# A change to a kernel

A Trainium2 kernel in raw Bass. Each change is traced through the code before it is run; then its result is given, and at the end why.

## The kernel

This version passes the check below. Parts that the changes do not touch are left out, as marked.

~~~python
from contextlib import ExitStack
import concourse.bass as bass
from concourse import mybir
ALU = mybir.AluOpType
ACT = mybir.ActivationFunctionType
AX = mybir.AxisListType
F32 = mybir.dt.float32
F16 = mybir.dt.float16
P = 128
LN_EPS = 1e-5
TOPK_EPS = 1e-20
ACT_SCALE = 64.0
W_SCALE = 64.0
HID_SCALE = 4.0
def flamingo_gated_layer(nc, x, ctx_kv, g_xattn, g_ffn, W, b, gamma, beta,
                         gate_w, w_gate, w_up, w_down, ws_gate, ws_up, ws_down, out):
    B, S, H = x.shape
    V = ctx_kv.shape[1]
    E, _, D = w_gate.shape
    assert S == P and H == P and D == 2 * P
    T = 4
    G = B // T
    TH = T * H
    TV = T * V
    NE = E + 1
    C = D // P
    UNITS = C * NE
    NBUF = 3
    UBUF = 3
    LAG = 2
    assert NE % NBUF == 0 and UNITS % UBUF == 0
    with ExitStack() as stack:
        def sb(name, shape, dt=F32):
            return stack.enter_context(nc.sbuf_tensor(name, shape, dt))
        def ps(name, shape):
            return stack.enter_context(nc.psum_tensor(name, shape, F32))
        def sem(name):
            return stack.enter_context(nc.semaphore(name))
        ident = sb("ident", [P, P])
        w_rows = sb("w_rows", [P, 2 * H])
        w_ctx_T = sb("w_ctx_T", [P, H])
        w_qry_T = sb("w_qry_T", [P, H])
        gain = sb("gain", [P, TH])
        shift = sb("shift", [P, TH])
        g_raw = sb("g_raw", [P, 2])
        g_tanh = sb("g_tanh", [P, 2])
        ffn_gain = sb("ffn_gain", [P, 1])
        first_code = sb("first_code", [P, T, E])
        w_f32 = sb("w_f32", [P, NE, 3, D])
        w_hi = sb("w_hi", [P, NE, 3, D], F16)
        w_lo = sb("w_lo", [P, NE, 3, D], F16)
        gw_f32 = sb("gw_f32", [P, E])
# ... lines 53 to 61 stand in the diff
        mean_x = sb("mean_x", [P, B])
        half_diff = sb("half_diff", [P, B])
        sq_sum = sb("sq_sum", [P, B])
        var_x = sb("var_x", [P, B])
        rstd_x = sb("rstd_x", [P, B])
# ... lines 67 to 81 stand in the diff
        x1 = sb("x1", [P, TH])
        hn = sb("hn", [P, TH])
        logit = sb("logit", [P, T, E])
        top = sb("top", [P, T])
        code = sb("code", [P, T, E])
        best = sb("best", [P, T])
        one1 = sb("one1", [P, T, E])
        logit2 = sb("logit2", [P, T, E])
# ... lines 90 to 95 stand in the diff
        sum_two = sb("sum_two", [P, T])
        weight = sb("weight", [P, T, E])
        silu = sb("silu", [P, UBUF, TH])
        hid = sb("hid", [P, UBUF, TH])
        hid_hi = sb("hid_hi", [P, NBUF, C, TH], F16)
        hid_lo = sb("hid_lo", [P, NBUF, C, TH], F16)
        gate_ps = [ps(f"gate_ps{c}", [P, TH]) for c in range(C)]
        up_ps = [ps(f"up_ps{c}", [P, TH]) for c in range(C)]
# ... lines 104 to 121 stand in the diff
        rstd_ready = sem("rstd_ready")
        xn_ready = sem("xn_ready")
        xT_in_ps = sem("xT_in_ps")
        ctxT_in_ps = sem("ctxT_in_ps")
# ... lines 126 to 135 stand in the diff
        proj_in_ps = sem("proj_in_ps")
        pn_ready = sem("pn_ready")
        x1_ready = sem("x1_ready")
        hn_ready = sem("hn_ready")
        hT_in_ps = sem("hT_in_ps")
        hT_hi_ready = sem("hT_hi_ready")
        hT_lo_ready = sem("hT_lo_ready")
        logit_in_ps = sem("logit_in_ps")
        logit_read = sem("logit_read")
        below_ready = sem("below_ready")
        expo_ready = sem("expo_ready")
        gate_in_ps = sem("gate_in_ps")
        up_in_ps = sem("up_in_ps")
        silu_ready = sem("silu_ready")
        hid_ready = sem("hid_ready")
        hid_hi_ready = sem("hid_hi_ready")
        hid_lo_ready = sem("hid_lo_ready")
        y_in_ps = sem("y_in_ps")
        y_added = sem("y_added")
        stored = sem("stored")
        x_d = x.rearrange("b p h -> p b h")
        out_d = out.rearrange("b p h -> p b h")
# ... lines 158 to 207 stand in the diff
            def rstd_pow(a, n):
                power(rstd[:, :], var_eps[:, :], T, norm_count(a, n))
            def shifted(a):
                pool.tensor_tensor(xs[:, :], x_all[:, bass.ts(a, TH)], shift[:, :], ALU.add).then_inc(pool_step, 1)
            def residual(a):
# ... lines 213 to 234 stand in the diff
            def body(g, last=False):
# ... lines 236 to 250 stand in the diff
            with pool.Fori(0, G - 1) as g:
                body(g)
# ... lines 253 to 297 stand in the diff
                act.wait_ge(gate_in_ps, u + 1)
                if not isinstance(u, int) or u >= UBUF:
                    act.wait_ge(hid_ready, u - UBUF + 1)
                act.activation(silu[:, b, :], gate_ps[c][:, :], ACT.Silu,
                               scale=1.0 / (ACT_SCALE * W_SCALE)).then_inc(silu_ready, 1)
            def hid_high(g, k, c):
                s = NE * g + k
                u = C * s + c
# ... lines 306 to 322 stand in the diff
            silu_unit(0, 1, 0)
            hid_high(0, 0, 1)
            silu_unit(0, 1, 1)
            hid_high(0, 1, 0)
            def body(g, last=False):
                for k in range(LAG, NE if last else NE + LAG):
                    silu_unit(g, k, 0)
# ... lines 330 to 346 stand in the diff
                body(g)
            body(G - 1, last=True)
        @block.vector
        def _(dve):
            chain = {"base": 0, "n": 0}
            def link(ins):
                chain["n"] += 1
                ins.then_inc(dve_step, 1)
                dve.wait_ge(dve_step, chain["base"] + chain["n"])
            def norm_stats(src, n, mean, var, scale=1.0):
                for t in range(n):
                    ins = dve.bn_stats(stats[:, t, :], src(t))
                link(ins)
                m_even, m_odd = stats[:, 0:n, 1], stats[:, 0:n, 4]
                m2, diff, sq = mean2[:, 0:n], half_diff[:, 0:n], sq_sum[:, 0:n]
                dve.tensor_tensor(m2, m_even, m_odd, ALU.add)
                dve.tensor_tensor(diff, m_even, m_odd, ALU.subtract)
                link(dve.tensor_tensor(sq, stats[:, 0:n, 2], stats[:, 0:n, 5], ALU.add))
                dve.tensor_scalar(mean, m2, 0.5, None, ALU.mult)
                link(dve.tensor_tensor(diff, diff, diff, ALU.mult))
                link(dve.scalar_tensor_tensor(out=sq, in0=diff, scalar=H / 4, in1=sq,
                                              op0=ALU.mult, op1=ALU.add))
                dve.tensor_scalar(var, sq, 1.0 / (H * scale * scale),
                                  LN_EPS / (scale * scale), ALU.mult, ALU.add).then_inc(var_ready, 1)
            def normalise(dst, src, mean, rstd):
                for t in range(T):
                    ins = dve.tensor_scalar(dst[:, tile_cols(t)], src(t), mean(t), rstd(t),
                                            ALU.subtract, ALU.mult)
                return ins
            def x_tile(a):
                return lambda t: x_all[:, bass.ds(a * TH + t * H, H)]
# ... lines 378 to 407 stand in the diff
                normalise(pn, proj_tile, column(mean), column(rstd)).then_inc(pn_ready, 1)
            def stats_x1(a):
                dve.wait_ge(x1_ready, a + 1)
                norm_stats(x1_tile, T, mean[:, :], var_eps[:, :], ACT_SCALE)
            def norm_x1(a):
                dve.wait_ge(rstd_ready, norm_count(a, 1))
                if not (isinstance(a, int) and a == 0):
                    dve.wait_ge(hT_in_ps, a)
                normalise(hn, x1_tile, column(mean), column(rstd)).then_inc(hn_ready, 1)
            def hT_low(a):
                dve.wait_ge(hT_hi_ready, a + 1)
                cols = bass.ts(a, TH)
                dve.tensor_tensor(hT_lo[:, cols], bank_a[:, :], hT_hi[:, cols],
                                  ALU.subtract).then_inc(hT_lo_ready, 1)
            def over(v):
                return v[:, :].unsqueeze(2).to_broadcast([P, T, E])
            def route_pick_first(a):
                dve.wait_ge(logit_in_ps, a + 1)
                dve.tensor_scalar(logit[:, :, :], bank_b[:, 0:T * E].rearrange("p (t e) -> p t e", e=E),
                                  1.0 / (ACT_SCALE * W_SCALE), None, ALU.mult).then_inc(logit_read, 1)
                dve.wait_ge(logit_read, a + 1)
                link(dve.tensor_reduce(top[:, :], logit[:, :, :], AX.X, ALU.max))
                dve.tensor_tensor(below_top[:, :, :], logit[:, :, :], over(top),
                                  ALU.subtract).then_inc(below_ready, 1)
                link(dve.tensor_tensor(code[:, :, :], logit[:, :, :], over(top), ALU.is_ge))
                link(dve.tensor_tensor(code[:, :, :], code[:, :, :], first_code[:, :, :], ALU.mult))
                link(dve.tensor_reduce(best[:, :], code[:, :, :], AX.X, ALU.max))
                link(dve.tensor_tensor(one1[:, :, :], first_code[:, :, :], over(best), ALU.is_equal))
            def route_pick_second():
                link(dve.scalar_tensor_tensor(out=logit2[:, :, :], in0=one1[:, :, :], scalar=-1e30,
                                              in1=logit[:, :, :], op0=ALU.mult, op1=ALU.add))
                link(dve.tensor_reduce(top[:, :], logit2[:, :, :], AX.X, ALU.max))
                link(dve.tensor_tensor(code[:, :, :], logit2[:, :, :], over(top), ALU.is_ge))
                link(dve.tensor_tensor(code[:, :, :], code[:, :, :], first_code[:, :, :], ALU.mult))
                link(dve.tensor_reduce(best[:, :], code[:, :, :], AX.X, ALU.max))
                link(dve.tensor_tensor(one2[:, :, :], first_code[:, :, :], over(best), ALU.is_equal))
                link(dve.tensor_tensor(picked[:, :, :], one1[:, :, :], one2[:, :, :], ALU.add))
            def route_weights(a):
                dve.wait_ge(expo_ready, a + 1)
                dve.tensor_reduce(sum_all[:, :], expo[:, :, :], AX.X, ALU.add)
                link(dve.tensor_tensor(chosen[:, :, :], expo[:, :, :], picked[:, :, :], ALU.mult))
                link(dve.tensor_reduce(sum_two[:, :], chosen[:, :, :], AX.X, ALU.add))
                link(dve.scalar_tensor_tensor(out=sum_two[:, :], in0=sum_all[:, :], scalar=TOPK_EPS,
                                              in1=sum_two[:, :], op0=ALU.mult, op1=ALU.add))
                link(dve.reciprocal(sum_two[:, :], sum_two[:, :]))
                link(dve.tensor_scalar(sum_two[:, :], sum_two[:, :], ffn_gain[:, 0:1], None, ALU.mult))
                link(dve.tensor_tensor(weight[:, :, :], chosen[:, :, :], over(sum_two), ALU.mult))
            def hid_unit(g, k, c):
                u = C * (NE * g + k) + c
                b = (C * k + c) % UBUF
                dve.wait_ge(up_in_ps, u + 1)
                dve.wait_ge(silu_ready, u + 1)
                if not isinstance(u, int) or u >= UBUF:
                    dve.wait_ge(hid_lo_ready, u - UBUF + 1)
                dve.scalar_tensor_tensor(out=hid[:, b, :], in0=up_ps[c][:, :],
                                         scalar=HID_SCALE / (ACT_SCALE * W_SCALE), in1=silu[:, b, :],
                                         op0=ALU.mult, op1=ALU.mult).then_inc(hid_ready, 1)
            def add_y(g, k):
                s = NE * g + k
                dve.wait_ge(y_in_ps, 1 + s + 1)
                dve.wait_ge(y_added, 1 + s)
                if k == 0:
                    ins = dve.scalar_tensor_tensor(out=x_all[:, bass.ts(g, TH)], in0=y_ps[0][:, :],
                                                   scalar=ffn_gain[:, 0:1], in1=x1[:, :], op0=ALU.mult, op1=ALU.add)
                else:
                    for t in range(T):
                        xt = x_tile(g)(t)
                        ins = dve.scalar_tensor_tensor(out=xt, in0=y_ps[k % 2][:, tile_cols(t)],
# ... lines 476 to 555 stand in the diff
                assert chain["n"] == per_body, chain["n"]
            chain["base"], chain["n"] = before + (G - 1) * per_body, 0
            body(G - 1, last=True)
        @block.tensor
# ... lines 560 to 600 stand in the diff
                for t in range(T):
                    ins = pe.transpose(bank_a[:, tile_cols(t)], hn[:, tile_cols(t)], ident[:, :])
                ins.then_inc(hT_in_ps, 1)
            def route_logits(a):
                pe.wait_ge(hT_lo_ready, a + 1)
                for t in range(T):
                    cols = bass.ds(a * TH + t * S, S)
                    o = bank_b[:, tile_cols(t, E)]
                    pe.matmul(o, hT_hi[:, cols], gw_hi[:, :], start=True, stop=False)
                    pe.matmul(o, hT_hi[:, cols], gw_lo[:, :], start=False, stop=False)
                    ins = pe.matmul(o, hT_lo[:, cols], gw_hi[:, :], start=False, stop=True)
                ins.then_inc(logit_in_ps, 1)
            def gate_up(g, k, c):
                s = NE * g + k
                u = C * s + c
                cols = bass.ts(g + k // NE, TH)
                if k == NE and c == 0:
                    pe.wait_ge(hT_lo_ready, g + 2)
                for part, bank, free, done in ((0, gate_ps[c], silu_ready, gate_in_ps),
                                               (1, up_ps[c], hid_ready, up_in_ps)):
                    wh, wl = parts(part, k % NE)
                    if not isinstance(u, int) or u >= C:
                        pe.wait_ge(free, u - 1)
                    pe.matmul(bank[:, :], wh[:, c:D:C], hT_hi[:, cols], start=True, stop=False)
                    pe.matmul(bank[:, :], wh[:, c:D:C], hT_lo[:, cols], start=False, stop=False)
                    pe.matmul(bank[:, :], wl[:, c:D:C], hT_hi[:, cols], start=False,
                              stop=True).then_inc(done, 1)
            def down(g, k):
                s = NE * g + k
                wh, wl = parts(2, k)
                o = y_ps[k % 2]
                pe.wait_ge(hid_lo_ready, C * (s + 1))
                pe.wait_ge(y_added, 1 + (s if k == 0 else s - 1))
                for t in range(T):
                    for c in range(C):
                        hh = hid_hi[:, k % NBUF, c, tile_cols(t)]
                        hl = hid_lo[:, k % NBUF, c, tile_cols(t)]
                        pe.matmul(o[:, tile_cols(t)], hh, wh[:, tile_cols(c, P)], start=(c == 0), stop=False)
                        pe.matmul(o[:, tile_cols(t)], hh, wl[:, tile_cols(c, P)], start=False, stop=False)
                        ins = pe.matmul(o[:, tile_cols(t)], hl, wh[:, tile_cols(c, P)], start=False,
# ... lines 641 to 680 stand in the diff
            body(G - 1, last=True)
_INS = ["x", "ctx_1024", "g_xattn", "g_ffn", "L0_xattn_W", "L0_xattn_b", "L0_xattn_gamma", "L0_xattn_beta",
        "L0_ffn_gate_w", "L0_ffn_w_gate", "L0_ffn_w_up", "L0_ffn_w_down", "L0_ffn_ws_gate", "L0_ffn_ws_up",
        "L0_ffn_ws_down"]
def kernel(**inputs):
    import numpy as _np
    import concourse.bacc as _bacc
# ... lines 688 to 700 left out
~~~

## The check

Each version is built for the chip and then run in the instruction-level simulator with its race detector on. The run must end, and the outputs must be finite and agree with the reference within bounds. A version can fail by a data race, a semaphore race, a deadlock, NaN or inf, wrong values, a read of memory that it has not written, or a refusal by the build. The simulator fills memory that was never written with NaN and refuses most reads of bytes that still belong to an earlier tile.

## Change 1, to the kernel above

~~~diff
--- before.py
+++ after.py
@@ -53,9 +53,12 @@
         gw_hi = sb("gw_hi", [P, E], F16)
         gw_lo = sb("gw_lo", [P, E], F16)
         x_all = sb("x_all", [P, B * H])
+        expd = sb("expd", [P, B * V])
+        expd_sum = sb("expd_sum", [P, B])
+        query_W = sb("query_W", [P, B * H])
+        ctxW = sb("ctxW", [V + 1, B * H])
         hT_hi = sb("hT_hi", [P, B * S], F16)
         hT_lo = sb("hT_lo", [P, B * S], F16)
-        ctx_in = sb("ctx_in", [V, T, H])
         stats = sb("stats", [P, B, 6])
         mean2 = sb("mean2", [P, B])
         mean = sb("mean", [P, T])
@@ -67,15 +70,15 @@
         var_eps = sb("var_eps", [P, T])
         rstd = sb("rstd", [P, T])
         minus_half = sb("minus_half", [P, B])
+        ctx_in = sb("ctx_in", [V, T, H])
         xn = sb("xn", [P, TH])
         qT = sb("qT", [P, TH])
         cT = sb("cT", [P, TV])
         neg_max = sb("neg_max", [P, T])
         attn = sb("attn", [P, T, V])
-        attn_sum = sb("attn_sum", [P, T])
         attn_rec = sb("attn_rec", [P, T])
         attnT = sb("attnT", [V + 1, TH])
-        ctxW = sb("ctxW", [V + 1, TH])
+        proj = sb("proj", [P, TH])
         pn = sb("pn", [P, TH])
         pg = sb("pg", [P, TH])
         xs = sb("xs", [P, TH])
@@ -90,6 +93,7 @@
         one2 = sb("one2", [P, T, E])
         picked = sb("picked", [P, T, E])
         below_top = sb("below_top", [P, T, E])
+        euler = sb("euler", [P, T, E])
         expo = sb("expo", [P, T, E])
         chosen = sb("chosen", [P, T, E])
         sum_all = sb("sum_all", [P, T])
@@ -104,18 +108,23 @@
         y_ps = [ps(f"y_ps{i}", [P, TH]) for i in range(2)]
         bank_a = ps("bank_a", [P, 512])
         bank_b = ps("bank_b", [P, 512])
-        x_in = sem("x_in")
-        x_rest_in = sem("x_rest_in")
+        score_ps, ctxW_ps, query_ps, w_T_ps = y_ps[0], y_ps[1], gate_ps[0], up_ps[0]
+        x_parts = [(0, T), (T, 4 * T), (4 * T, B)]
+        x_in = [sem(f"x_in{i}") for i in range(len(x_parts))]
         ctx_landed = sem("ctx_landed")
         small_in = sem("small_in")
+        N_SMALL = 5 + 2 * T
         w_chunks = [(0, 1), (1, 3), (3, 6), (6, 9)]
         w_in = [sem(f"w_in{i}") for i in range(len(w_chunks))]
         ident_ready = sem("ident_ready")
         consts_ready = sem("consts_ready")
         tanh_ready = sem("tanh_ready")
         gain_ready = sem("gain_ready")
+        w_scaled = sem("w_scaled")
         w_hi_ready = sem("w_hi_ready")
         w_lo_ready = sem("w_lo_ready")
+        gw_hi_ready = sem("gw_hi_ready")
+        gw_ready = sem("gw_ready")
         dve_step = sem("dve_step")
         pool_step = sem("pool_step")
         var_ready = sem("var_ready")
@@ -126,10 +135,12 @@
         qT_ready = sem("qT_ready")
         cT_ready = sem("cT_ready")
         score_in_ps = sem("score_in_ps")
+        query_in_ps = sem("query_in_ps")
         ctxW_in_ps = sem("ctxW_in_ps")
         max_ready = sem("max_ready")
+        exp_ready = sem("exp_ready")
+        query_ready = sem("query_ready")
         ctxW_ready = sem("ctxW_ready")
-        exp_ready = sem("exp_ready")
         attn_ready = sem("attn_ready")
         attnT_in_ps = sem("attnT_in_ps")
         attnT_ready = sem("attnT_ready")
@@ -158,50 +169,61 @@
         ctx_d = ctx_kv.rearrange("b v h -> v b h")
         x_v = x_all[:, :].rearrange("p (b h) -> p b h", h=H)
         block = stack.enter_context(nc.Block())
+        NX = len(x_parts)
         def norm_count(a, n):
-            return n + 2 if isinstance(a, int) and a == 0 else 2 * a + n + 3
+            return NX + 2 * a + n + 1
+        def is_first(a):
+            return isinstance(a, int) and a == 0
         def tile_cols(t, n=H):
             return slice(t * n, (t + 1) * n)
         def parts(t, e):
             return w_hi[:, e, t, :], w_lo[:, e, t, :]
         @block.sync
         def _(sp):
-            sp.dma_start(x_v[:, 0:T, :], x_d[:, 0:T, :]).then_inc(x_in, 16)
+            def load_x(n):
+                lo, hi = x_parts[n]
+                sp.dma_start(x_v[:, lo:hi, :], x_d[:, lo:hi, :]).then_inc(x_in[n], 16)
+            def load_weights(n):
+                lo, hi = w_chunks[n]
+                if lo == 0:
+                    loads = ((0, ws_gate), (1, ws_up), (2, ws_down.rearrange("(p c) h -> p (c h)", c=C)))
+                    for part, src in loads:
+                        sp.dma_start(w_f32[:, 0, part, :], src).then_inc(w_in[n], 16)
+                    return
+                loads = ((0, w_gate, "e h d -> h e d"), (1, w_up, "e h d -> h e d"),
+                         (2, w_down, "e (p c) h -> p e (c h)"))
+                for part, src, order in loads:
+                    sizes = {"c": C} if part == 2 else {}
+                    sp.dma_start(w_f32[:, lo:hi, part, :],
+                                 src[lo - 1:hi - 1].rearrange(order, **sizes)).then_inc(w_in[n], 16)
+            load_x(0)
             sp.dma_start(ctx_in[:, :, :], ctx_d[:, 0:T, :]).then_inc(ctx_landed, 16)
-            sp.dma_start(w_rows[:, :], W).then_inc(small_in, 16)
-            sp.dma_start(g_raw[:, 0:1], g_xattn.partition_broadcast(P)).then_inc(small_in, 16)
-            sp.dma_start(g_raw[:, 1:2], g_ffn.partition_broadcast(P)).then_inc(small_in, 16)
-            sp.dma_start(gw_f32[:, :], gate_w).then_inc(small_in, 16)
-            for t in range(T):
-                sp.dma_start(gain[:, tile_cols(t)], gamma.partition_broadcast(P)).then_inc(small_in, 16)
-                sp.dma_start(shift[:, tile_cols(t)], beta.partition_broadcast(P)).then_inc(small_in, 16)
-                sp.dma_start(ctxW[V:V + 1, tile_cols(t)], b.unsqueeze(0)).then_inc(small_in, 16)
-            sp.dma_start(x_v[:, T:B, :], x_d[:, T:B, :]).then_inc(x_rest_in, 16)
-            def load_ctx(a):
+            load_x(1)
+            load_x(2)
+            for n in range(len(w_chunks)):
+                load_weights(n)
+            with sp.Fori(1, G) as a:
                 sp.wait_ge(ctxT_in_ps, a)
                 sp.dma_start(ctx_in[:, :, :], ctx_d[:, bass.ts(a, T), :]).then_inc(ctx_landed, 16)
             def store(g):
                 sp.wait_ge(y_added, 1 + NE * (g + 1))
                 sp.dma_start(out_d[:, bass.ts(g, T), :], x_v[:, bass.ts(g, T), :]).then_inc(stored, 16)
-            load_ctx(1)
-            with sp.Fori(0, G - 2) as g:
-                load_ctx(g + 2)
+            with sp.Fori(0, G) as g:
                 store(g)
-            store(G - 2)
-            store(G - 1)
             sp.wait_ge(stored, 16 * G)
         @block.gpsimd
         def _(pool):
             pool.memset(ident[:, :], 0.0).then_inc(pool_step, 1)
+            pool.memset(minus_half[:, :], -0.5).then_inc(consts_ready, 1)
+            pool.wait_ge(pool_step, 1)
+            pool.affine_select(out=ident[:, :], in_=ident[:, :], compare_op=ALU.not_equal, fill=1.0,
+                               base=0, pattern=[[-1, P]], channel_multiplier=1).then_inc(ident_ready, 1)
+            pool.memset(attnT[:, :], 1.0).then_inc(consts_ready, 1)
             for e in range(E):
                 last = pool.memset(first_code[:, :, e:e + 1], float(E - e))
             last.then_inc(consts_ready, 1)
-            pool.memset(minus_half[:, :], -0.5).then_inc(consts_ready, 1)
-            pool.memset(attnT[:, :], 1.0).then_inc(consts_ready, 1)
-            pool.wait_ge(consts_ready, 3)
-            pool.wait_ge(pool_step, 1)
-            pool.affine_select(out=ident[:, :], in_=ident[:, :], compare_op=ALU.not_equal, fill=1.0,
-                               base=0, pattern=[[-1, P]], channel_multiplier=1).then_inc(ident_ready, 1)
+            pool.memset(euler[:, :, :], 2.718281828459045).then_inc(consts_ready, 1)
+            pool.wait_ge(consts_ready, 4)
             def power(dst, src, n, count):
                 pool.wait_ge(var_ready, count)
                 pool.tensor_tensor(dst, src, minus_half[:, 0:n], ALU.pow).then_inc(rstd_ready, 1)
@@ -213,22 +235,43 @@
                 pool.wait_ge(pn_ready, a + 1)
                 pool.tensor_tensor(pg[:, :], pn[:, :], gain[:, :], ALU.mult).then_inc(pool_step, 1)
                 pool.wait_ge(pool_step, 3 + 2 * a)
-                if not (isinstance(a, int) and a == 0):
+                if not is_first(a):
                     pool.wait_ge(y_added, 1 + NE * (a - 1) + 1)
                 pool.tensor_tensor(x1[:, :], xs[:, :], pg[:, :], ALU.add).then_inc(x1_ready, 1)
+            def route_exp(a):
+                pool.wait_ge(below_ready, a + 1)
+                pool.tensor_tensor(expo[:, :, :], euler[:, :, :], below_top[:, :, :], ALU.pow).then_inc(expo_ready, 1)
             def hid_low(g, k, c):
                 s = NE * g + k
                 u = C * s + c
                 pool.wait_ge(hid_hi_ready, u + 1)
                 pool.tensor_tensor(hid_lo[:, k % NBUF, c, :], hid[:, (C * k + c) % UBUF, :],
                                    hid_hi[:, k % NBUF, c, :], ALU.subtract).then_inc(hid_lo_ready, 1)
-            power(rstd_x[:, 0:T], var_x[:, 0:T], T, 1)
+            def scale_weights(e):
+                for n, (lo, _) in enumerate(w_chunks):
+                    if e == lo:
+                        pool.wait_ge(w_in[n], 48)
+                flat = w_f32[:, e, :, :].rearrange("p a d -> p (a d)")
+                pool.tensor_scalar(flat, flat, W_SCALE, 1.0, ALU.mult, ALU.mult).then_inc(w_scaled, 1)
+            def weight_low(e):
+                pool.wait_ge(w_hi_ready, e + 1)
+                pool.tensor_tensor(w_lo[:, e, :, :].rearrange("p a d -> p (a d)"),
+                                   w_f32[:, e, :, :].rearrange("p a d -> p (a d)"),
+                                   w_hi[:, e, :, :].rearrange("p a d -> p (a d)"),
+                                   ALU.subtract).then_inc(w_lo_ready, 1)
+            for n, (lo, hi) in enumerate(x_parts):
+                power(rstd_x[:, lo:hi], var_x[:, lo:hi], hi - lo, n + 1)
             pool.wait_ge(gain_ready, 2)
             shifted(0)
+            scale_weights(0)
+            for e in range(1, NE):
+                scale_weights(e)
+                weight_low(e - 1)
+            weight_low(NE - 1)
             rstd_pow(0, 0)
             residual(0)
             rstd_pow(0, 1)
-            power(rstd_x[:, T:B], var_x[:, T:B], B - T, 4)
+            route_exp(0)
             hid_low(0, 0, 0)
             hid_low(0, 0, 1)
             hid_low(0, 1, 0)
@@ -236,15 +279,17 @@
                 for k in range(LAG, NE if last else NE + LAG):
                     hid_low(g, k - 1, 1)
                     if not last:
-                        if k == 6:
+                        if k == 5:
                             rstd_pow(g + 1, 0)
                         if k == 7:
                             rstd_pow(g + 1, 1)
+                        if k == 10:
+                            route_exp(g + 1)
                     hid_low(g, k, 0)
                     if not last:
-                        if k == 4:
+                        if k == 3:
                             shifted(g + 1)
-                        if k == 6:
+                        if k == 5:
                             residual(g + 1)
                 if last:
                     hid_low(g, NE - 1, 1)
@@ -253,45 +298,52 @@
             body(G - 1, last=True)
         @block.scalar
         def _(act):
-            for n, (lo, hi) in enumerate(w_chunks):
-                if lo == 0:
-                    act.dma_start(w_f32[:, 0, 0, :], ws_gate).then_inc(w_in[n], 16)
-                    act.dma_start(w_f32[:, 0, 1, :], ws_up).then_inc(w_in[n], 16)
-                    act.dma_start(w_f32[:, 0, 2, :],
-                                  ws_down.rearrange("(p c) h -> p (c h)", c=C)).then_inc(w_in[n], 16)
-                else:
-                    act.dma_start(w_f32[:, lo:hi, 0, :],
-                                  w_gate[lo - 1:hi - 1].rearrange("e h d -> h e d")).then_inc(w_in[n], 16)
-                    act.dma_start(w_f32[:, lo:hi, 1, :],
-                                  w_up[lo - 1:hi - 1].rearrange("e h d -> h e d")).then_inc(w_in[n], 16)
-                    act.dma_start(w_f32[:, lo:hi, 2, :],
-                                  w_down[lo - 1:hi - 1].rearrange("e (p c) h -> p e (c h)", c=C)).then_inc(w_in[n], 16)
-            act.wait_ge(small_in, 16 * (4 + 3 * T))
+            act.dma_start(w_rows[:, :], W).then_inc(small_in, 16)
+            act.dma_start(g_raw[:, 0:1], g_xattn.partition_broadcast(P)).then_inc(small_in, 16)
+            act.dma_start(g_raw[:, 1:2], g_ffn.partition_broadcast(P)).then_inc(small_in, 16)
+            act.dma_start(gw_f32[:, :], gate_w).then_inc(small_in, 16)
+            for t in range(T):
+                act.dma_start(gain[:, tile_cols(t)], gamma.partition_broadcast(P)).then_inc(small_in, 16)
+                act.dma_start(shift[:, tile_cols(t)], beta.partition_broadcast(P)).then_inc(small_in, 16)
+            act.dma_start(ctxW[V:V + 1, :].rearrange("o (b h) -> o b h", h=H),
+                          b.unsqueeze(0).unsqueeze(0).to_broadcast([1, B, H])).then_inc(small_in, 16)
+            act.wait_ge(small_in, 16 * N_SMALL)
             act.activation(g_tanh[:, :], g_raw[:, :], ACT.Tanh).then_inc(tanh_ready, 1)
-            def evac_T(a):
+            act.mul(gw_hi[:, :], gw_f32[:, :], W_SCALE).then_inc(gw_hi_ready, 1)
+            def evac_qT(a):
                 act.wait_ge(xT_in_ps, a + 1)
-                if not (isinstance(a, int) and a == 0):
-                    act.wait_ge(proj_in_ps, a)
+                if not is_first(a):
+                    act.wait_ge(query_in_ps, a)
                 act.copy(qT[:, :], bank_a[:, :]).then_inc(qT_ready, 1)
+            def evac_cT(a):
                 act.wait_ge(ctxT_in_ps, a + 1)
+                if not is_first(a):
+                    act.wait_ge(ctxW_in_ps, a)
                 act.copy(cT[:, :], bank_b[:, 0:TV]).then_inc(cT_ready, 1)
             def softmax_exp(a):
                 act.wait_ge(max_ready, a + 1)
                 for t in range(T):
-                    ins = act.activation(attn[:, t, :], bank_a[:, tile_cols(t, V)], ACT.Exp,
-                                         bias=neg_max[:, t:t + 1], accum_out=attn_sum[:, t:t + 1])
+                    ins = act.activation(expd[:, bass.ds(a * TV + t * V, V)], score_ps[:, tile_cols(t, V)],
+                                         ACT.Exp, bias=neg_max[:, t:t + 1],
+                                         accum_out=expd_sum[:, bass.ds(a * T + t, 1)])
                 ins.then_inc(exp_ready, 1)
+            def evac_query(a):
+                act.wait_ge(query_in_ps, a + 1)
+                act.copy(query_W[:, bass.ts(a, TH)], query_ps[:, :]).then_inc(query_ready, 1)
+            def weight_high(e):
+                act.wait_ge(w_scaled, e + 1)
+                act.copy(w_hi[:, e, :, :].rearrange("p a d -> p (a d)"),
+                         w_f32[:, e, :, :].rearrange("p a d -> p (a d)")).then_inc(w_hi_ready, 1)
             def evac_attnT(a):
                 act.wait_ge(attnT_in_ps, a + 1)
-                if isinstance(a, int) and a == 0:
-                    act.wait_ge(consts_ready, 3)
+                if is_first(a):
+                    act.wait_ge(consts_ready, 4)
+                else:
+                    act.wait_ge(proj_in_ps, a)
                 act.copy(attnT[0:V, :], bank_a[0:V, :]).then_inc(attnT_ready, 1)
             def hT_high(a):
                 act.wait_ge(hT_in_ps, a + 1)
                 act.copy(hT_hi[:, bass.ts(a, TH)], bank_a[:, :]).then_inc(hT_hi_ready, 1)
-            def route_exp(a):
-                act.wait_ge(below_ready, a + 1)
-                act.activation(expo[:, :, :], below_top[:, :, :], ACT.Exp).then_inc(expo_ready, 1)
             def silu_unit(g, k, c):
                 u = C * (NE * g + k) + c
                 b = (C * k + c) % UBUF
@@ -306,17 +358,23 @@
                 act.wait_ge(hid_ready, u + 1)
                 act.wait_ge(y_in_ps, 1 + NE * g + max(k - NBUF + 1, 0))
                 act.copy(hid_hi[:, k % NBUF, c, :], hid[:, (C * k + c) % UBUF, :]).then_inc(hid_hi_ready, 1)
-            evac_T(0)
-            act.wait_ge(w_in[0], 48)
-            act.mul(w_hi[:, 0, :, :], w_f32[:, 0, :, :], W_SCALE).then_inc(w_hi_ready, 1)
-            act.mul(gw_hi[:, :], gw_f32[:, :], W_SCALE).then_inc(w_hi_ready, 1)
-            softmax_exp(0)
-            evac_attnT(0)
-            for n, (lo, hi) in enumerate(w_chunks[1:]):
-                act.wait_ge(w_in[n + 1], 48)
-                for e in range(lo, hi):
-                    act.mul(w_hi[:, e, :, :], w_f32[:, e, :, :], W_SCALE).then_inc(w_hi_ready, 1)
-            hT_high(0)
+            evac_qT(0)
+            evac_cT(0)
+            def scores_body(a, last=False):
+                softmax_exp(a)
+                if not last:
+                    evac_qT(a + 1)
+                    evac_cT(a + 1)
+                evac_query(a)
+            with act.Fori(0, G - 1) as a:
+                scores_body(a)
+            scores_body(G - 1, last=True)
+            for e in range(NE):
+                weight_high(e)
+                if e == 0:
+                    evac_attnT(0)
+                if e == 2:
+                    hT_high(0)
             silu_unit(0, 0, 0)
             silu_unit(0, 0, 1)
             hid_high(0, 0, 0)
@@ -330,17 +388,11 @@
                     hid_high(g, k - 1, 1)
                     if not last:
                         if k == 3:
-                            evac_T(g + 1)
-                        if k == 5:
                             evac_attnT(g + 1)
+                        if k == 8:
+                            hT_high(g + 1)
                     silu_unit(g, k, 1)
                     hid_high(g, k, 0)
-                    if k == 3:
-                        route_exp(g)
-                        if not last:
-                            softmax_exp(g + 1)
-                    if k == 8 and not last:
-                        hT_high(g + 1)
                 if last:
                     hid_high(g, NE - 1, 1)
             with act.Fori(0, G - 1) as g:
@@ -378,30 +430,33 @@
             def column(v, a=0):
                 return lambda t: v[:, bass.ds(a * T + t, 1)]
             def norm_x(a):
-                if isinstance(a, int) and a == 0:
-                    dve.wait_ge(rstd_ready, 1)
-                else:
+                if not is_first(a):
                     dve.wait_ge(xT_in_ps, a)
                 normalise(xn, x_tile(a), column(mean_x, a), column(rstd_x, a)).then_inc(xn_ready, 1)
             def row_max(a):
                 dve.wait_ge(score_in_ps, a + 1)
-                dve.tensor_reduce(neg_max[:, :], bank_a[:, 0:TV].rearrange("p (t v) -> p t v", v=V),
+                if not is_first(a):
+                    dve.wait_ge(exp_ready, a)
+                dve.tensor_reduce(neg_max[:, :], score_ps[:, 0:TV].rearrange("p (t v) -> p t v", v=V),
                                   AX.X, ALU.max, negate=True).then_inc(max_ready, 1)
             def evac_ctxW(a):
                 dve.wait_ge(ctxW_in_ps, a + 1)
-                dve.tensor_copy(ctxW[0:V, :], bank_b[0:V, :]).then_inc(ctxW_ready, 1)
+                dve.tensor_copy(ctxW[0:V, bass.ts(a, TH)], ctxW_ps[0:V, :]).then_inc(ctxW_ready, 1)
             def attn_div(a):
-                dve.wait_ge(exp_ready, a + 1)
-                link(dve.reciprocal(attn_rec[:, :], attn_sum[:, :]))
-                for t in range(T):
-                    ins = dve.tensor_scalar(attn[:, t, :], attn[:, t, :], attn_rec[:, t:t + 1], None, ALU.mult)
+                if not is_first(a):
+                    dve.wait_ge(attnT_in_ps, a)
+                link(dve.reciprocal(attn_rec[:, :], expd_sum[:, bass.ts(a, T)]))
+                for t in range(T):
+                    ins = dve.tensor_scalar(attn[:, t, :], expd[:, bass.ds(a * TV + t * V, V)],
+                                            attn_rec[:, t:t + 1], None, ALU.mult)
                 ins.then_inc(attn_ready, 1)
             def proj_tile(t):
-                return bank_b[:, tile_cols(t)]
+                return proj[:, tile_cols(t)]
             def x1_tile(t):
                 return x1[:, tile_cols(t)]
             def stats_proj(a):
                 dve.wait_ge(proj_in_ps, a + 1)
+                link(dve.tensor_tensor(proj[:, :], bank_b[:, :], query_W[:, bass.ts(a, TH)], ALU.add))
                 norm_stats(proj_tile, T, mean[:, :], var_eps[:, :])
             def norm_proj(a):
                 dve.wait_ge(rstd_ready, norm_count(a, 0))
@@ -476,80 +531,80 @@
                                                        scalar=weight[:, t, k - 1:k], in1=xt,
                                                        op0=ALU.mult, op1=ALU.add)
                 ins.then_inc(y_added, 1)
-            dve.wait_ge(x_in, 16)
-            norm_stats(x_tile(0), T, mean_x[:, 0:T], var_x[:, 0:T])
+            def stats_x(n):
+                lo, hi = x_parts[n]
+                dve.wait_ge(x_in[n], 16)
+                norm_stats(x_tile(lo // T), hi - lo, mean_x[:, lo:hi], var_x[:, lo:hi])
+            stats_x(0)
+            dve.wait_ge(y_in_ps, 1)
+            dve.tensor_copy(w_ctx_T[:, :], w_T_ps[:, 0:H])
+            dve.tensor_copy(w_qry_T[:, :], w_T_ps[:, H:2 * H]).then_inc(y_added, 1)
+            dve.wait_ge(rstd_ready, 1)
             norm_x(0)
+            stats_x(1)
+            dve.wait_ge(rstd_ready, 2)
+            norm_x(1)
+            row_max(0)
+            evac_ctxW(0)
+            stats_x(2)
+            norm_x(2)
+            dve.wait_ge(rstd_ready, 3)
+            with dve.Fori(1, G - 2) as a:
+                row_max(a)
+                norm_x(a + 2)
+                evac_ctxW(a)
+            for a in (G - 2, G - 1):
+                row_max(a)
+                evac_ctxW(a)
             dve.wait_ge(tanh_ready, 1)
             dve.tensor_scalar(gain[:, :], gain[:, :], g_tanh[:, 0:1], None, ALU.mult).then_inc(gain_ready, 1)
             dve.tensor_scalar(shift[:, :], shift[:, :], g_tanh[:, 0:1], None, ALU.mult).then_inc(gain_ready, 1)
             link(dve.tensor_scalar(ffn_gain[:, :], g_tanh[:, 1:2], 1.0 / (HID_SCALE * W_SCALE), None, ALU.mult))
-            dve.wait_ge(y_in_ps, 1)
-            dve.tensor_copy(w_ctx_T[:, :], y_ps[0][:, 0:H])
-            dve.tensor_copy(w_qry_T[:, :], y_ps[0][:, H:2 * H]).then_inc(y_added, 1)
-            def weight_low(dst, src, high, n):
-                dve.wait_ge(w_hi_ready, n)
-                return dve.scalar_tensor_tensor(out=dst, in0=src, scalar=W_SCALE, in1=high,
-                                                op0=ALU.mult, op1=ALU.subtract)
-            weight_low(w_lo[:, 0, :, :].rearrange("p a d -> p (a d)"), w_f32[:, 0, :, :].rearrange("p a d -> p (a d)"),
-                       w_hi[:, 0, :, :].rearrange("p a d -> p (a d)"), 1).then_inc(w_lo_ready, 1)
-            weight_low(gw_lo[:, :], gw_f32[:, :], gw_hi[:, :], 2).then_inc(w_lo_ready, 1)
-            row_max(0)
-            evac_ctxW(0)
+            dve.wait_ge(gw_hi_ready, 1)
+            dve.scalar_tensor_tensor(out=gw_lo[:, :], in0=gw_f32[:, :], scalar=W_SCALE, in1=gw_hi[:, :],
+                                     op0=ALU.mult, op1=ALU.subtract).then_inc(gw_ready, 1)
+            dve.wait_ge(exp_ready, G)
+            dve.wait_ge(query_ready, G)
             attn_div(0)
             stats_proj(0)
             norm_proj(0)
             stats_x1(0)
             norm_x1(0)
-            for e in range(1, NE):
-                weight_low(w_lo[:, e, :, :].rearrange("p a d -> p (a d)"),
-                           w_f32[:, e, :, :].rearrange("p a d -> p (a d)"),
-                           w_hi[:, e, :, :].rearrange("p a d -> p (a d)"), 2 + e).then_inc(w_lo_ready, 1)
             hT_low(0)
             route_pick_first(0)
             route_pick_second()
-            dve.wait_ge(x_rest_in, 16)
-            norm_stats(x_tile(1), B - T, mean_x[:, T:B], var_x[:, T:B])
             for k in range(LAG):
                 for c in range(C):
                     hid_unit(0, k, c)
-            dve.wait_ge(rstd_ready, norm_count(0, 1) + 1)
             def body(g, last=False):
                 for k in range(LAG, NE + LAG):
                     if k < NE or not last:
                         hid_unit(g, k, 0)
                     if not last:
                         if k == 2:
-                            norm_x(g + 1)
-                        if k == 4:
                             attn_div(g + 1)
-                        if k == 6:
-                            norm_proj(g + 1)
                         if k == 7:
-                            stats_x1(g + 1)
+                            norm_x1(g + 1)
+                        if k == 8:
+                            hT_low(g + 1)
                         if k == 10:
                             route_pick_second()
-                    if k == 4:
+                    if k == 3:
                         route_weights(g)
                     if k < NE or not last:
                         hid_unit(g, k, 1)
                     if not last:
-                        if k == 3:
-                            row_max(g + 1)
-                            evac_ctxW(g + 1)
+                        if k == 4:
+                            stats_proj(g + 1)
                         if k == 5:
-                            stats_proj(g + 1)
-                        if k == 7:
-                            norm_x1(g + 1)
-                        if k == 8:
-                            hT_low(g + 1)
+                            norm_proj(g + 1)
+                        if k == 6:
+                            stats_x1(g + 1)
                         if k == 9:
                             route_pick_first(g + 1)
-                    if k == 4:
-                        add_y(g, 1)
-                    if k != 3:
-                        add_y(g, k - LAG)
+                    add_y(g, k - LAG)
             before = chain["n"]
-            per_body = 27
+            per_body = 28
             with dve.Fori(0, G - 1) as g:
                 chain["base"], chain["n"] = before + g * per_body, 0
                 body(g)
@@ -560,41 +615,52 @@
         def _(pe):
             def transpose_in(a):
                 pe.wait_ge(xn_ready, a + 1)
-                if not (isinstance(a, int) and a == 0):
-                    pe.wait_ge(hT_lo_ready, a)
+                if not is_first(a):
+                    pe.wait_ge(qT_ready, a)
                 for t in range(T):
                     ins = pe.transpose(bank_a[:, tile_cols(t)], xn[:, tile_cols(t)], ident[:, :])
                 ins.then_inc(xT_in_ps, 1)
                 pe.wait_ge(ctx_landed, 16 * (a + 1))
-                if not (isinstance(a, int) and a == 0):
-                    pe.wait_ge(logit_read, a)
+                if not is_first(a):
+                    pe.wait_ge(cT_ready, a)
                 for t in range(T):
                     ins = pe.transpose(bank_b[:, tile_cols(t, V)], ctx_in[:, t, :], ident[0:V, 0:V])
                 ins.then_inc(ctxT_in_ps, 1)
             def scores(a):
                 pe.wait_ge(qT_ready, a + 1)
                 pe.wait_ge(cT_ready, a + 1)
-                for t in range(T):
-                    ins = pe.matmul(bank_a[:, tile_cols(t, V)], qT[:, tile_cols(t)], cT[:, tile_cols(t, V)],
+                if not is_first(a):
+                    pe.wait_ge(exp_ready, a)
+                for t in range(T):
+                    ins = pe.matmul(score_ps[:, tile_cols(t, V)], qT[:, tile_cols(t)], cT[:, tile_cols(t, V)],
                                     start=True, stop=True)
                 ins.then_inc(score_in_ps, 1)
-                for t in range(T):
-                    ins = pe.matmul(bank_b[0:V, tile_cols(t)], cT[:, tile_cols(t, V)], w_ctx_T[:, :],
+                if not is_first(a):
+                    pe.wait_ge(query_ready, a)
+                for t in range(T):
+                    ins = pe.matmul(query_ps[:, tile_cols(t)], qT[:, tile_cols(t)], w_qry_T[:, :],
+                                    start=True, stop=True)
+                ins.then_inc(query_in_ps, 1)
+                if not is_first(a):
+                    pe.wait_ge(ctxW_ready, a)
+                for t in range(T):
+                    ins = pe.matmul(ctxW_ps[0:V, tile_cols(t)], cT[:, tile_cols(t, V)], w_ctx_T[:, :],
                                     start=True, stop=True)
                 ins.then_inc(ctxW_in_ps, 1)
             def transpose_attn(a):
                 pe.wait_ge(attn_ready, a + 1)
+                if not is_first(a):
+                    pe.wait_ge(hT_lo_ready, a)
                 for t in range(T):
                     ins = pe.transpose(bank_a[0:V, tile_cols(t)], attn[:, t, :], ident[:, :])
                 ins.then_inc(attnT_in_ps, 1)
             def project(a):
                 pe.wait_ge(attnT_ready, a + 1)
-                pe.wait_ge(ctxW_ready, a + 1)
-                for t in range(T):
-                    pe.matmul(bank_b[:, tile_cols(t)], attnT[:, tile_cols(t)], ctxW[:, tile_cols(t)],
-                              start=True, stop=False)
-                    ins = pe.matmul(bank_b[:, tile_cols(t)], qT[:, tile_cols(t)], w_qry_T[:, :],
-                                    start=False, stop=True)
+                if not is_first(a):
+                    pe.wait_ge(logit_read, a)
+                for t in range(T):
+                    ins = pe.matmul(bank_b[:, tile_cols(t)], attnT[:, tile_cols(t)],
+                                    ctxW[:, bass.ds(a * TH + t * H, H)], start=True, stop=True)
                 ins.then_inc(proj_in_ps, 1)
             def transpose_h(a):
                 pe.wait_ge(hn_ready, a + 1)
@@ -641,40 +707,44 @@
                                         stop=(c == C - 1))
                 ins.then_inc(y_in_ps, 1)
             pe.wait_ge(ident_ready, 1)
-            pe.wait_ge(small_in, 16 * (4 + 3 * T))
-            pe.transpose(y_ps[0][:, 0:H], w_rows[:, 0:H], ident[:, :])
-            pe.transpose(y_ps[0][:, H:2 * H], w_rows[:, H:2 * H], ident[:, :]).then_inc(y_in_ps, 1)
+            pe.wait_ge(small_in, 16 * N_SMALL)
+            pe.transpose(w_T_ps[:, 0:H], w_rows[:, 0:H], ident[:, :])
+            pe.transpose(w_T_ps[:, H:2 * H], w_rows[:, H:2 * H], ident[:, :]).then_inc(y_in_ps, 1)
             transpose_in(0)
             pe.wait_ge(y_added, 1)
-            scores(0)
+            with pe.Fori(0, G - 1) as a:
+                transpose_in(a + 1)
+                scores(a)
+            scores(G - 1)
+            pe.wait_ge(exp_ready, G)
+            pe.wait_ge(query_ready, G)
+            pe.wait_ge(ctxW_ready, G)
             transpose_attn(0)
             project(0)
             transpose_h(0)
-            pe.wait_ge(w_lo_ready, 1 + NE)
+            pe.wait_ge(gw_ready, 1)
             route_logits(0)
             for k in range(LAG):
+                pe.wait_ge(w_lo_ready, k + 1)
                 for c in range(C):
                     gate_up(0, k, c)
+            pe.wait_ge(w_lo_ready, NE)
             def body(g, last=False):
                 for k in range(LAG, NE + LAG):
                     if k < NE or not last:
                         gate_up(g, k, 0)
                     if not last:
-                        if k == 5:
+                        if k == 4:
                             project(g + 1)
-                        if k == 8:
-                            transpose_h(g + 1)
                         if k == 9:
                             route_logits(g + 1)
                     if k < NE or not last:
                         gate_up(g, k, 1)
                     if not last:
                         if k == 2:
-                            transpose_in(g + 1)
-                        if k == 3:
-                            scores(g + 1)
-                        if k == 4:
                             transpose_attn(g + 1)
+                        if k == 7:
+                            transpose_h(g + 1)
                     down(g, k - LAG)
             with pe.Fori(0, G - 1) as g:
                 body(g)
~~~

### Trace

1. The diff, in order.
 - Buffers: adds expd, expd_sum, query_W, proj, euler; widens ctxW to B*H; removes attn_sum.
 - PSUM and semaphores: aliases score_ps, ctxW_ps, query_ps, w_T_ps on y_ps, gate_ps[0], up_ps[0]; makes x_in a list; adds w_scaled, gw_hi_ready, gw_ready, query_in_ps, query_ready.
 - norm_count becomes NX + 2a + n + 1. SP loads x in three parts, then weights, then all ctx tiles.
 - Pool: constants reordered; route_exp by pow; scale_weights and weight_low moved here; body slots shift.
 - ACT: small DMAs moved here; evacuations split; scores_body loop; weight_high loop with evac_attnT(0) and hT_high(0) inside it.
 - DVE: stats_x parts, the score loop, proj sum, body slots, per_body 28.
 - PE: score phase as a loop, new waits, body slots.

2. Buffers and banks. Is a borrowed bank still being read when the expert phase writes it? PE runs `pe.wait_ge(exp_ready, G)`, `pe.wait_ge(query_ready, G)` and `pe.wait_ge(ctxW_ready, G)` before transpose_attn(0), which covers y_ps[0], gate_ps[0] and y_ps[1]. For up_ps[0], `pe.wait_ge(y_added, 1)` follows the DVE copies of w_T_ps. Those four aliases are covered. B and V are not printed, so an SBUF total cannot be formed.

3. x parts and counts. x_parts gives NX = 3, parts (0,4), (4,16), (16,B). var_ready reaches 3 from stats_x(0..2); stats_proj(0) makes it 4 and norm_count(0,0) = 3+0+0+1 = 4; stats_x1(0) makes 5 = norm_count(0,1). For a=1 the values are 6 and 7. `norm_x(2)` stands before `dve.wait_ge(rstd_ready, 3)`: does it read an unready rstd? norm_x(2) uses tiles 8..11, in part 1, and rstd_ready 2 was already awaited. norm_x(4) is the first to need part 2, and that runs in the loop after the wait. The counts agree.

4. The score loop. First trip on PE: transpose_in(1) needs xn_ready 2, qT_ready 1, ctx_landed 32, cT_ready 1. SP issues tile 1 at ctxT_in_ps 1, supplied by transpose_in(0). scores(0) then lets DVE run row_max(0) and evac_ctxW(0). ACT runs softmax_exp(0), evac_qT(1) on query_in_ps 1, evac_cT(1) on ctxW_in_ps 1, evac_query(0). scores(1) needs exp_ready 1, query_ready 1, ctxW_ready 1, all available. A middle trip a=2 on DVE: row_max(2), then norm_x(4) awaiting xT_in_ps 4, supplied by transpose_in(3), which PE runs before scores(2). The last DVE loop trip a=G-3 makes norm_x(G-1); row_max(G-2) and row_max(G-1) follow outside. This phase ends.

5. ctxW's bias row. ACT's DMA writes ctxW[V:V+1] in all B blocks and PE awaits `16 * N_SMALL`. N_SMALL = 5+2T = 13; the DMAs are 4 + 8 + 1 = 13. The row is written before project reads it.

6. per_body. attn_div 1, two norm_stats 8, the new proj link 1, route_pick_first 5, route_pick_second 7, route_weights 6: 28, as the constant says.

7. The weight preparation across Pool and ACT. Pool's prologue order is:
 `scale_weights(0)`, then `for e in range(1, NE): scale_weights(e); weight_low(e - 1)`, then `weight_low(NE - 1)`, then `rstd_pow(0, 0)`, `residual(0)`, `rstd_pow(0, 1)`.
 weight_low(e) begins `pool.wait_ge(w_hi_ready, e + 1)`.
 ACT's order is `for e in range(NE): weight_high(e)`, with evac_attnT(0) after e == 0 and hT_high(0) after e == 2. From w_chunks, which ends at 9, NE is 9.
 Question: can ACT pass hT_high(0) while Pool is still inside its weight loop?

8. By hand. Pool scales 0 and 1 (w_scaled 2), then weight_low(0) needs w_hi_ready 1. ACT weight_high(0) supplies it. ACT then waits in evac_attnT(0) for attnT_in_ps 1. That comes from PE transpose_attn(0) on attn_ready 1, from DVE attn_div(0). DVE's earlier waits are exp_ready G, query_ready G, tanh_ready, gw_hi_ready; none needs Pool's weight loop, and gain_ready, which Pool needs, is raised by DVE earlier still. So evac_attnT(0) passes. Pool scales 2; weight_low(1) awaits w_hi_ready 2, from weight_high(1). Pool scales 3; weight_low(2) awaits 3, from weight_high(2). ACT now enters hT_high(0) with w_hi_ready at 3. Pool scales 4 and enters weight_low(3), which awaits w_hi_ready 4.

9. Who frees hT_high(0)? It awaits `act.wait_ge(hT_in_ps, a + 1)` = 1, raised by PE transpose_h(0), which awaits hn_ready 1. DVE norm_x1(0) raises that, after norm_proj(0), which awaits rstd_ready norm_count(0, 0) = 4. Pool's three power calls on the x parts leave rstd_ready at 3. The fourth increment is rstd_pow(0, 0), which in Pool's program stands after weight_low(NE - 1). Pool stands at weight_low(3), whose fourth w_hi_ready increment is weight_high(3), placed after hT_high(0) in ACT's program.

10. Is there another supplier? w_hi_ready is incremented only in weight_high; the old gw_hi increment on it became gw_hi_ready. rstd_ready is incremented only in power. rstd_pow(0,0) has no other call site before. Each engine executes its own waits in program order, so nothing can step around them. The cycle is Pool weight_low(3) → ACT weight_high(3) behind hT_high(0) → PE transpose_h(0) → DVE norm_proj(0) → Pool rstd_pow(0,0) behind weight_low(3).

11. Remaining places. route_exp(g+1) overwrites expo after below_ready g+2, which DVE raises past route_weights(g): ordered. transpose_attn(g+1) on bank_a awaits hT_lo_ready g+1: ordered. project(g+1) on bank_b awaits logit_read g+1: ordered. w_f32 is scaled in place before `w_scaled` releases ACT's read, and weight_low follows that read: ordered.

12. Weighing. No race was found ahead of the stall, and the operands examined are legal for their engines. The ring in step 10 is met on every schedule during the prologue, before any expert unit starts. The forecast is that ACT, Pool, DVE and PE stop with w_hi_ready at 3 and rstd_ready at 3, and the run does not end.

Verdict before the run: it deadlocks (chance of passing: 3 in 100).

### Result

The version deadlocked.

~~~text
DeadlockException: Deadlock detected!
simulate(): machine quiescent with 47 timeline(s) still parked — deadlock:
  core 0 I-1068: parked on SemWait { wait: SyncWait { sync_type: semaphore, id: 121, ant_name: Some("rstd_ready"), wait_mode: sem_ge_imm, wait_value: Some(4), wait_reg: None }, receive_overhead_ns: 7 }
  core 0 I-153: parked on SemWait { wait: SyncWait { sync_type: semaphore, id: 114, ant_name: Some("w_hi_ready"), wait_mode: sem_ge_imm, wait_value: Some(4), wait_reg: None }, receive_overhead_ns: 35 }
[cut]
~~~

## Trying a fix

Step 10's ring is the fault: rstd_ready parked at 4 is norm_proj(0), w_hi_ready parked at 4 is Pool's weight_low(3); the message is cut after these. Moving hT_high(0) behind ACT's weight loop supplies every w_hi_ready count and leaves Pool's order untouched.

~~~diff
--- before.py
+++ after.py
@@ -374,6 +374,5 @@
                 if e == 0:
                     evac_attnT(0)
-                if e == 2:
-                    hT_high(0)
+            hT_high(0)
             silu_unit(0, 0, 0)
             silu_unit(0, 0, 1)
~~~

ACT now raises w_hi_ready to 9 with only evac_attnT(0) between, which needs no weight_low. Pool then reaches rstd_pow(0, 0), and norm_proj(0), transpose_h(0) and hT_high(0) follow. No count or buffer changes. The body slots were followed through k = 10 without another ring, and chain length stays 28. The remaining risk is a race or a build refusal in code that the stall kept from running. Chance of passing: 85 in 100.

The patched version passed the check.

The pass confirms that ordering ACT's `hT_high(0)` after all nine `weight_high` calls opens the ring; the patched version was not run on a chip. It cures the fault and gives up the slot of `hT_high(0)` inside the weight loop. Pool's `rstd_pow(0, 0)`, `residual(0)` and `rstd_pow(0, 1)` before `weight_low(3)` would be another place to mend, not tried here.

## Why change 1 failed

The rule is that an engine does not pass its own unmet wait, so a supplier placed behind such a wait supplies nothing until that wait is met. The code shows the whole ring; the message, before it is cut, shows two of its waits. The earlier kernel had `hT_high(0)` after ACT's weight loop, and DVE made `w_lo`, so Pool's program held no wait on the weights. A chip would hang too: the Trainium skill's page on hangs names unsatisfiable semaphore waits as a cause.

The trace in hindsight. The forecast of a deadlock was right, by the true cause. Steps 8 to 10 decided it: step 8 followed ACT into `hT_high(0)`, and steps 9 and 10 closed the ring. Recounted, 13 small DMAs and 28 links per body both hold. Step 1 is false in one detail: SP loads ctx tile 0 right after the first x part, and only the later ctx tiles come after the weights.

Step 8's list of earlier DVE waits leaves out `rstd_ready` 1 to 3, `x_in`, `y_in_ps` and the score phase's own waits, but none of them needs Pool's weight loop, so the finding stands. The failing run stopped before the expert phase and could not test the race closings of steps 2 and 11 there. The patched version ran through that phase with those lines unchanged, and the race detector reported nothing.

To carry over. When a preparation loop moves to another engine and gains a semaphore handshake, list both engines' program orders and follow each wait placed inside the loop to its supplier, checking that no supplier stands behind a handshake that can be met only after that wait has passed.
